# A change to a kernel

A Trainium2 kernel in raw Bass. Each change is traced through the code before it is run; then its result is given, and at the end why.

## The inputs

From the reference program:

~~~python
kernel_name = 'mk_gnn_preln_d4_gnn_r32_743ca8'
~~~

The reference program's inputs, by name, type and shape:

~~~text
x: float32 [625, 512]
src: int32 [20000]
dst: int32 [20000]
edge_type_10: int32 [20000]
edge_weight: float32 [20000]
node_vec1: float32 [625, 1]
L0_gnn_W1: float32 [512, 512]
L0_gnn_b1: float32 [512]
L0_gnn_W2: float32 [512, 512]
L0_gnn_b2: float32 [512]
L1_gnn_W1: float32 [512, 64]
L1_gnn_b1: float32 [64]
L1_gnn_W2: float32 [64, 512]
L1_gnn_b2: float32 [512]
L2_gnn_f_w1: float32 [64, 16]
L2_gnn_f_b1: float32 [16]
L2_gnn_f_w2: float32 [16, 16]
L2_gnn_f_b2: float32 [16]
L2_gnn_s1_w: float32 [4, 16, 512]
L2_gnn_s1_b: float32 [4, 512]
L2_gnn_b1_w: float32 [4, 16, 512]
L2_gnn_b1_b: float32 [4, 512]
L2_gnn_wq: float32 [4, 512, 512]
L2_gnn_bq: float32 [4, 512]
L2_gnn_wk: float32 [4, 512, 512]
L2_gnn_bk: float32 [4, 512]
L2_gnn_wv: float32 [4, 512, 512]
L2_gnn_bv: float32 [4, 512]
L2_gnn_wo: float32 [4, 512, 512]
L2_gnn_bo: float32 [4, 512]
L2_gnn_s2_w: float32 [4, 16, 512]
L2_gnn_s2_b: float32 [4, 512]
L2_gnn_b2_w: float32 [4, 16, 512]
L2_gnn_b2_b: float32 [4, 512]
L2_gnn_m_w1: float32 [4, 512, 512]
L2_gnn_m_b1: float32 [4, 512]
L2_gnn_m_w2: float32 [4, 512, 512]
L2_gnn_m_b2: float32 [4, 512]
L3_gnn_Wq: float32 [2, 512, 512]
L3_gnn_bq: float32 [2, 512]
L3_gnn_Wk: float32 [2, 512, 512]
L3_gnn_bk: float32 [2, 512]
L3_gnn_Wv: float32 [2, 512, 512]
L3_gnn_bv: float32 [2, 512]
L3_gnn_Ws: float32 [2, 512, 512]
L3_gnn_bs: float32 [2, 512]
L3_gnn_W1: float32 [512, 1024]
L3_gnn_b1: float32 [1024]
L3_gnn_W2: float32 [1024, 512]
L3_gnn_b2: float32 [512]
L3_gnn_ln_g: float32 [512]
L3_gnn_ln_b: float32 [512]
~~~

## The kernel

This version passes the check below. Parts that the changes do not touch are left out, as marked.

~~~python
from contextlib import ExitStack
import concourse.bass as bass
import numpy as np
from concourse import mybir
FP32, F32R = mybir.dt.float32, mybir.dt.float32r
BF16, FP16, I32 = mybir.dt.bfloat16, mybir.dt.float16, mybir.dt.int32
ALU = mybir.AluOpType
ACT = mybir.ActivationFunctionType
N, D, E = 625, 512, 20000
TILES, R = 5, 125
C = D // 128
H2 = 314
W = 2 * H2
SLOTS = 4
# ... lines 15 to 17 left out
BLOCKS, HEADS2 = 4, 4
LAYERS, HEADS3 = 2, 8
SCALE2, SCALE3 = float(np.sqrt(D // HEADS2)), float(np.sqrt(D // HEADS3))
# ... lines 21 to 24 left out
COND = 16
ET = E // R
CHUNKS = 5
CT = ET // CHUNKS
PACK = 4096.0
ROUND = 1.5 * 2 ** 23
class Jobs:
    def __init__(self, ring, names, times=1):
        self.filled, self.drained, counts = ring
        self.at = {n: (i % SLOTS, i // SLOTS) for i, n in enumerate(names)}
        assert len(self.at) == len(names)
        self.before = list(counts)
        self.uses = [sum(i % SLOTS == s for i in range(len(names))) for s in range(SLOTS)]
        counts[:] = [b + times * n for b, n in zip(counts, self.uses)]
    def count(self, name, it):
        s, k = self.at[name]
        return it * self.uses[s] + (self.before[s] + k)
    def wait_filled(self, eng, name, it=0):
        s = self.at[name][0]
        eng.wait_ge(self.filled[s], self.count(name, it) + 1)
        return s
    def wait_drained(self, eng, name, it=0):
        eng.wait_ge(self.drained[self.at[name][0]], self.count(name, it) + 1)
    def acquire(self, eng, name, it=0):
        n = self.count(name, it)
        if not isinstance(n, int) or n > 0:
            eng.wait_ge(self.drained[self.at[name][0]], n)
        return self.at[name][0]
class Steps:
    def __init__(self, sem, per_body=0):
        self.sem, self.per_body, self.n, self.it = sem, per_body, 0, 0
    def body(self, it):
        assert isinstance(it, int) and it == 0 or self.n in (0, self.per_body), (self.sem, self.n)
        self.it, self.n = it, 0
    def done(self, ins):
        ins.then_inc(self.sem, 1)
# ... lines 61 to 67 left out
def attention_jobs(heads, spot1, spot2):
    names = []
    for h in range(heads):
        for t in range(TILES):
            names.append(f"s{h}_{t}")
            u = h * TILES + t - LAG
            if u >= 0:
                names.append(f"t{u // TILES}_{u % TILES}")
            if u >= 0 and u % TILES == TILES - 1:
                names += spot1(h)
                names.append(f"pv{u // TILES}")
            if t == TILES - 2:
                names += spot2(h)
    for u in range(heads * TILES - LAG, heads * TILES):
        names.append(f"t{u // TILES}_{u % TILES}")
    return names + [f"pv{heads - 1}"]
def build(nc, a, out):
    sizes = dict(res=10240, mask=12576, w0=16384, w1=16384, w2=16384, yt=20480, qk=20096, v=20480,
                 p=12576, pt=25120, ot=20096, ws=8192, cond=2528, rows=6144, small=4096)
    origin, at = (nc.sbuf_base + 31) // 32 * 32, {}
    for name, size in sizes.items():
        at[name] = origin
        origin += size
    assert origin <= nc.sbuf_usable_end, (origin, nc.sbuf_usable_end)
    def sb(name, region, shape, dtype=FP32, skip=0):
        return nc.alloc_sbuf_tensor_at(name, shape, dtype, offset=at[region] + skip, align_bytes=16)
# ... lines 94 to 102 left out
    ps = [nc.alloc_psum_tensor(f"ps{s}", [128, 1024], FP32) for s in range(SLOTS)]
    def wide(s, p0=0, p1=128):
        return ps[s][p0:p1, :].rearrange("p (a b) -> p a b", a=2)[:, :, 0:H2]
    def blocks(s, n, p=128):
        return ps[s][0:p, 0:128 * n].rearrange("p (a b) -> p a b", a=n)[:, :, 0:R]
# ... lines 108 to 121 left out
    denom = small("denom", [R, SMALL_RING])
    rinv = small("rinv", [R, SMALL_RING])
    b0c = small("b0c", [128, C])
    bq2 = small("bq2", [128, BLOCKS * C])
    bk2 = small("bk2", [128, BLOCKS * C])
    bm2 = small("bm2", [128, BLOCKS * C])
    bq3 = small("bq3", [128, LAYERS * C])
    bk3 = small("bk3", [128, LAYERS * C])
    bs3 = small("bs3", [128, LAYERS * C])
    b1c3 = small("b1c3", [128, 2 * C])
    xn = sb("xn", "p", [R, 2, D])
    y1 = sb("y1", "p", [R, D], skip=2 * D * 4)
    y2 = sb("y2", "p", [R, 2, D], skip=3 * D * 4)
    vtmp = sb("vtmp", "ot", [R, 2, D])
    ftmp = sb("ftmp", "p", [128, 2, W])
    prob = sb("prob", "p", [R, RING_P, W])
    yt = pair("yt", "yt", [128, C, W])
    q = [pair(f"q{n}", "qk", [128, W], 2 * n * W * 4) for n in range(2)]
    k = [pair(f"k{n}", "qk", [128, W], (4 + 2 * n) * W * 4) for n in range(2)]
    v = pair("v", "v", [R, TILES, D])
    ht = pair("ht", "v", [128, C, W])
    pt = pair("pt", "pt", [R, TILES, W])
    ot = pair("ot", "ot", [128, C, W])
    rows = [sb(f"row{n}", "rows", [R, D], FP32, n * D * 4) for n in range(3)]
    cond = sb("cond", "cond", [128, W], F32R)
    ws_raw = sb("ws_raw", "ws", [128, 2, D])
    ws = sb("ws", "ws", [128, 2, D], F32R, 2 * D * 4)
    def sem(name):
        return nc.alloc_semaphore(name)
    def row(ap):
        return ap.rearrange("(a n) -> a n", a=1).to_broadcast([R, D])
# ... lines 153 to 173 stand in the diff
            ins = pe.transpose(ps[s][0:rows_out, 128 * b:128 * b + rows_in], source(b),
                               ident[0:rows_in, 0:rows_in])
        ins.then_inc(jobs.filled[s], 1)
    def t_slice(t):
        return slice(t * R, (t + 1) * R)
    def proj(weights, act):
        return (lambda c: (lambda i, kk: weights[i][:, kk, c * 128:(c + 1) * 128])), (lambda j, kk: act[j][:, kk, :])
    def split_weights(pool, steps, slot, split_sem, pieces=range(C), cols=D):
        for kk in pieces:
            own(pool)
            steps.done(pool.tensor_scalar(w[slot][0][:, kk, 0:cols], w_raw[slot][:, kk, 0:cols], 1.0, 1.0,
                                          ALU.mult, ALU.mult))
            steps.wait(pool)
            pool.tensor_tensor(w[slot][1][:, kk, 0:cols], w_raw[slot][:, kk, 0:cols],
                               w[slot][0][:, kk, 0:cols].bitcast(FP32), ALU.subtract).then_inc(split_sem, 1)
    def dve_stats(dve, steps, t, source, stats_done):
        steps.done(dve.bn_stats(stats[:, t, :], source))
        steps.wait(dve)
        own(dve)
        dve.bn_aggr(mv[:, t, :], stats[:, t, :]).then_inc(stats_done, 1)
    def pool_rstd(pool, steps, t, rstd_done):
        own(pool)
        steps.done(pool.tensor_scalar(rstd[:, t:t + 1], mv[:, t, 1:2], EPS, 1.0, ALU.add, ALU.mult))
        steps.wait(pool)
        steps.done(pool.tensor_tensor(rstd[:, t:t + 1], rstd[:, t:t + 1], neg_half[:, :], ALU.pow))
        steps.wait(pool)
        own(pool)
        pool.tensor_scalar(nmr[:, t:t + 1], mv[:, t, 0:1], rstd[:, t:t + 1], -1.0, ALU.mult,
                           ALU.mult).then_inc(rstd_done, 1)
    def act_hi(act, jobs, name, it, out_ap, in_ap, hi_done, bias=0.0):
        jobs.wait_filled(act, name, it)
        act.activation(out_ap, in_ap, ACT.Identity, bias=bias).then_inc(hi_done, 1)
    def pe_scores(pe, jobs, h, t, it, qs, ks, r0, r1):
        pe_wide(pe, jobs, f"s{h}_{t}", it, lambda i, kk: qs[i][r0:r1, t_slice(t)], lambda j, kk: ks[j][r0:r1, :], 1, R)
    def pe_prob_transposes(pe, jobs, u, it, units, scaled):
        pe.wait_ge(scaled, it * units + u + 1)
# ... lines 210 to 218 stand in the diff
        o = u % SMALL_RING
        own(dve)
        dve.tensor_tensor_reduce(out=halves(prob[:, u % RING_P, :]), in0=wide(s, 0, R),
                                 in1=halves(mask[:, u % TILES, :]), scale=-scale, scalar=1e20, op0=ALU.add,
                                 op1=ALU.min, accum_out=low[:, o:o + 1]).then_inc(jobs.drained[s], 1)
    def act_exp(act, jobs, u, it, exp_done):
        jobs.wait_drained(act, f"s{u // TILES}_{u % TILES}", it)
        o = u % SMALL_RING
        act.activation(prob[:, u % RING_P, :], prob[:, u % RING_P, :], ACT.Exp, bias=low[:, o:o + 1], scale=-1.0,
                       accum_out=denom[:, o:o + 1]).then_inc(exp_done, 1)
    def dve_inverse(dve, steps, u, it, units, exp_done, rinv_done):
        dve.wait_ge(exp_done, it * units + u + 1)
        o = u % SMALL_RING
        steps.done(dve.tensor_scalar(rinv[:, o:o + 1], denom[:, o:o + 1], 1e-16, None, ALU.add))
        steps.wait(dve)
        dve.reciprocal(rinv[:, o:o + 1], rinv[:, o:o + 1]).then_inc(rinv_done, 1)
    def pool_scale(pool, u, it, units, rinv_done, scaled):
        pool.wait_ge(rinv_done, it * units + u + 1)
        o = u % SMALL_RING
        own(pool)
        pool.tensor_scalar(prob[:, u % RING_P, :], prob[:, u % RING_P, :], rinv[:, o:o + 1], 1.0, ALU.mult,
                           ALU.mult).then_inc(scaled, 1)
    def pt_view(part, t):
        return pt[part][:, :, t_slice(t)]
    cnt = sb("cnt", "p", [R, TILES, W])
    ids = [sb(n, "rows", [R, ET], I32, skip) for n, skip in (("dst_i", 0), ("src_i", 640))]
    dstf = sb("dstf", "rows", [R, ET], FP32, 1280)
    srcf = sb("srcf", "rows", [R, ET], FP32, 1920)
    srcm = sb("srcm", "rows", [R, ET], FP32, 2560)
    srcv = sb("srcv", "rows", [R, ET], FP32, 3200)
    upper = sb("upper", "rows", [R, ET], FP32, 3840)
    node = sb("node", "qk", [R, W], FP16)
    OH = 4
    oh_d = sb("oh_d", "qk", [R, OH, W], BF16, 1280)
    oh_s = sb("oh_s", "qk", [R, OH, H2], BF16, 1280 + OH * W * 2)
    above = sb("above", "ws", [R, 2, H2])
    below = sb("below", "ws", [R, 2, H2], FP32, 2 * H2 * 4)
    quotient = sb("quotient", "cond", [R, H2])
    h_pair = pair("h", "yt", [R, TILES, D])
    def bank(n, cols=H2):
        return ps[n // 2][0:R, 512 * (n % 2):512 * (n % 2) + cols]
# ... lines 260 to 270 left out
    with nc.Block() as block:
        @block.sync
        def _(sp):
# ... lines 274 to 286 left out
        def _(pool):
# ... lines 288 to 300 left out
            def add(c):
                for m in range(TILES):
# ... lines 303 to 305 left out
                    pool.tensor_tensor(cnt[:, m, 0:H2], cnt[:, m, 0:H2], below[:, n % 2, :],
                                       ALU.add).then_inc(s_added, 1)
                    pool.tensor_tensor(cnt[:, m, H2:W], cnt[:, m, H2:W], above[:, n % 2, :],
# ... lines 309 to 319 left out
        def _(dve):
# ... lines 321 to 325 left out
            steps.done(dve.tensor_scalar(upper[:], srcf[:], float(H2), None, ALU.is_ge))
            steps.wait(dve)
            dve.tensor_scalar(srcv[:], upper[:], PACK - 1, 1.0, ALU.mult, ALU.add).then_inc(s_idf, 1)
            dve.scalar_tensor_tensor(out=srcm[:], in0=upper[:], scalar=-float(H2), in1=srcf[:], op0=ALU.mult,
# ... lines 330 to 332 left out
            def onehots(tile, o, first):
# ... lines 334 to 337 left out
                dve.tensor_scalar(oh_s[:, o, :], node[:, 0:H2], srcm[:, bass.ds(tile, 1)],
# ... lines 339 to 372 left out
        def _(act):
# ... lines 374 to 381 left out
        def _(pe):
            def edge_tile(c, tile, o, start, stop):
                pe.wait_ge(s_oh, 2 * tile + 2)
                for m in range(TILES):
                    ins = pe.matmul(bank((c * TILES + m) % 8), oh_d[:, o, t_slice(m)], oh_s[:, o, :], start=start,
                                    stop=stop)
                ins.then_inc(s_ohu, 1)
                return ins
            for c in range(CHUNKS):
# ... lines 391 to 397 left out
                for o in range(OH):
                    ins = edge_tile(c, c * CT + CT - OH + o, o, False, o == OH - 1)
                pe.wait_ge(s_ohu, (c + 1) * CT)
                pe.sem_inc(s_cf, 1)
    bi = pair("bi", "pt", [R, TILES, W])
# ... lines 403 to 405 left out
    def ai(part, t):
        return ai_hi[:, t, :] if part == 0 else ai_lo[:, t, :] if t < 3 else ai_lo2[:, t - 3, :]
# ... lines 408 to 412 left out
    r_sum = sb("r_sum", "pt", [R, TILES, HID], FP32, 8 * W * 4)
# ... lines 414 to 422 left out
    noise = sb("noise", "pt", [64, W])
    phase = sb("phase", "pt", [64, W], FP32, W * 4)
    turns = sb("turns", "pt", [64, W], I32, 2 * W * 4)
    angle = sb("angle", "pt", [64, W], FP32, 3 * W * 4)
    emb = sb("emb", "pt", [64, W], FP32, 4 * W * 4)
    pre = sb("pre", "pt", [COND, W], FP32, 5 * W * 4)
    sig = sb("sig", "pt", [COND, W], FP32, 6 * W * 4)
    cond_hi = sb("cond_hi", "pt", [128, W], F32R, 7 * W * 4)
    CONST = 8 * W * 4 + TILES * HID * 4
    act1 = sb("act1", "pt", [32, W], FP32, CONST)
    f_w1 = sb("f_w1", "pt", [64, COND], FP32, CONST + W * 4)
    f_w2 = sb("f_w2", "pt", [COND + 1, 128], FP32, CONST + W * 4 + 64)
    f_b1 = sb("f_b1", "pt", [COND, 1], FP32, CONST + W * 4 + 592)
    freq = sb("freq", "pt", [64, 1], FP32, CONST + W * 4 + 624)
    quarter = sb("quarter", "pt", [64, 1], FP32, CONST + W * 4 + 656)
    shift = sb("shift", "pt", [64, 1], FP32, CONST + W * 4 + 688)
# ... lines 439 to 441 left out
    tail = ["o0", "o1", "c1", "o2", "o3", "y0", "o4", "y1", "r", "y2", "y3", "y4", "c2", "ga"]
# ... lines 443 to 445 left out
    jobs = Jobs(ring, names)
    s_hi, s_ai, s_relu, s_fd = sem("g_hi"), sem("g_ai_split"), sem("g_relu"), sem("g_f_split")
# ... lines 448 to 471 left out
    def split_ws(pool, steps):
        own(pool)
# ... lines 474 to 482 left out
    with nc.Block() as block:
        @block.sync
        def _(sp):
# ... lines 486 to 521 left out
        def _(pool):
# ... lines 523 to 528 left out
            pool.memset(bi[0][:, :, N:W].bitcast(FP32), 0.0).then_inc(s_pad, 1)
            pool.memset(bi[1][:, :, N:W].bitcast(FP32), 0.0).then_inc(s_pad, 1)
# ... lines 531 to 548 left out
            for count, tile, value in ((1, f_w2, 0.0), (2, act1, 1.0)):
                pool.memset(tile[:], value).then_inc(s_k, 1)
                pool.wait_ge(s_k, count)
            for quad in range(2):
                part = slice(32 * quad, 32 * quad + 32)
                steps.done(pool.iota(freq[part, :], [[0, 1]], base=1, channel_multiplier=1,
                                     allow_small_or_imprecise_dtypes=True))
                steps.done(pool.memset(quarter[part, :], 0.25 * quad))
                steps.done(pool.memset(shift[part, :], float(np.pi / 2) * quad))
# ... lines 558 to 573 left out
            for part in yt:
                steps.done(pool.memset(part[:, :, N:W].bitcast(FP32), 0.0))
# ... lines 576 to 580 left out
            for part in pt:
                steps.done(pool.memset(part[:, :, N:W].bitcast(FP32), 0.0))
            steps.wait(pool)
        @block.scalar
        def _(act):
# ... lines 586 to 589 left out
            for t in range(TILES):
# ... lines 591 to 593 left out
                act.activation(bi[0][:, t, 0:N].rearrange("p (a b) -> p a b", a=TILES), blocks(s, TILES, R),
                               ACT.Copy).then_inc(s_hi, 1)
            for c in range(C):
                s = jobs.at[f"g{c}"][0]
# ... lines 598 to 600 left out
            for c in range(C):
                s = jobs.wait_filled(act, f"f{c}")
                if c >= 2:
                    act.wait_ge(s_fd, c - 1)
# ... lines 605 to 614 left out
            for t in range(TILES + 1):
# ... lines 616 to 619 left out
                if t > 0:
                    s = jobs.at[f"y{t - 1}"][0]
# ... lines 622 to 625 left out
            s = jobs.at["ga"][0]
# ... lines 627 to 632 left out
        def _(dve):
            steps = Steps(s_vg)
            hi = 0
            def lo(name, out_ap, in_ap, hi_ap):
# ... lines 637 to 639 left out
                s = jobs.at[name][0]
                dve.tensor_tensor(out_ap, in_ap(s), hi_ap.bitcast(FP32), ALU.subtract).then_inc(jobs.drained[s], 1)
# ... lines 642 to 684 left out
            for t in range(TILES):
                five = lambda ap: ap[:, t, 0:N].rearrange("p (a b) -> p a b", a=TILES)
                lo(f"b{t}", five(bi[1]), lambda s: blocks(s, TILES, R), five(bi[0]))
# ... lines 688 to 691 left out
            for c in range(C):
# ... lines 693 to 695 left out
                dve.tensor_tensor(ft[1][:, c, :], rtmp[:, c % 2, :], ft[0][:, c, :].bitcast(FP32),
                                  ALU.subtract).then_inc(s_fd, 1)
# ... lines 698 to 701 left out
            def residual(name, t):
                s = jobs.wait_filled(dve, name)
                dve.tensor_tensor(x[:, t, :], ps[s][0:R, 0:D], x[:, t, :], ALU.add).then_inc(jobs.drained[s], 1)
# ... lines 705 to 708 left out
                jobs.wait_drained(dve, f"o{t}")
                dve_stats(dve, steps, t, x[:, t, :], s_st)
                if t > 2:
                    lo_y(t - 3)
            for t in range(2, TILES):
                lo_y(t)
                if t == 3:
                    act_one()
            s = jobs.wait_filled(dve, "r")
            dve.wait_ge(s_r1, 16)
            dve.wait_ge(s_pad, 6)
            dve.tensor_tensor(r_sum[:], ps[s][0:R, 0:TILES * HID].rearrange("p (a b) -> p a b", a=TILES),
                              b1row[:].rearrange("p (a b) -> p a b", a=1).to_broadcast([R, TILES, HID]),
                              ALU.add).then_inc(jobs.drained[s], 1)
            jobs.wait_drained(dve, "r")
            steps.done(dve.tensor_scalar(r_act[:], r_sum[:], 0.0, None, ALU.max))
            steps.wait(dve)
            steps.done(dve.tensor_copy(r_nat[0][:, :, 0:HID], r_act[:]))
            steps.wait(dve)
            dve.tensor_tensor(r_nat[1][:, :, 0:HID], r_act[:], r_nat[0][:, :, 0:HID].bitcast(FP32),
                              ALU.subtract).then_inc(s_r, 1)
            lo("ga", halves(gt[1][:]), wide, halves(gt[0][:]))
            dve.wait_ge(s_c2, 2)
            s = jobs.at["c2"][0]
            dve.tensor_tensor(halves(cond[64:128, :]), wide(s, 64, 128), halves(cond_hi[64:128, :].bitcast(FP32)),
                              ALU.subtract).then_inc(jobs.drained[s], 1)
            for t in range(TILES):
                residual(f"p{t}", t)
                jobs.wait_drained(dve, f"p{t}")
                dve_stats(dve, steps, t, x[:, t, :], s_st)
        @block.tensor
# ... lines 740 to 754 stand in the diff
                    cols = slice(half * H2, half * H2 + H2)
                    if name == "c1":
                        ins = pe.matmul(ps[s][0:COND, 512 * half:512 * half + H2], f_w1[:], emb[:, cols], start=True,
                                        stop=True)
                    else:
                        ins = pe.matmul(ps[s][:, 512 * half:512 * half + H2], f_w2[:], act1[0:COND + 1, cols],
                                        start=True, stop=True)
                ins.then_inc(jobs.filled[s], 1)
            def r_tile(t):
                jobs.wait_drained(pe, f"y{t}")
                return matmul3(pe, ps[r_slot][0:R, t * HID:(t + 1) * HID], lambda i, kk: ht1[i][:, kk, t_slice(t)],
                               lambda j, kk: w_l1[1 + j][:, kk * HID:(kk + 1) * HID], C)
            for name in tail[:-1]:
# ... lines 768 to 774 stand in the diff
                    if t >= 2:
                        r_tile(t - 1)
                elif name == "r":
                    pe.wait_ge(s_w2, 1)
                    r_slot = jobs.acquire(pe, "r")
                    r_tile(0)
                elif name == "c1":
                    pe.wait_ge(s_sin, 1)
                    condition(name)
                else:
                    r_tile(TILES - 1).then_inc(jobs.filled[r_slot], 1)
                    pe.wait_ge(s_a1, 1)
                    pe.wait_ge(s_fw, 12 * 16)
                    condition(name)
            pe.wait_ge(s_r, 1)
            pe.wait_ge(s_ai, TILES)
            pe_wide(pe, jobs, "ga", 0, lambda i, kk: r_nat[i][:, kk, :], ai, TILES)
            jobs.wait_drained(pe, "ga")
            for t in range(TILES):
                pe_natural(pe, jobs, f"p{t}", 0, lambda i, kk: gt[i][:, t_slice(t)],
# ... lines 795 to 809 stand in the diff
    s_hi, s_st, s_rs, s_hn = sem("m_hi"), sem("m_stats"), sem("m_rstd"), sem("m_norm")
    s_ex, s_ri, s_sc = sem("m_exp"), sem("m_inverse"), sem("m_scaled")
    s_vh, s_vd, s_fd, s_xb = sem("m_v_hi"), sem("m_v_split"), sem("m_f_split"), sem("m_bias_added")
    s_pm, s_vm, s_xb2, s_w2h = sem("m_pool_steps"), sem("m_dve_steps"), sem("m_bias2_added"), sem("m_w2_hi")
    POOL_STEPS, DVE_STEPS = 2 * 2 * TILES + 6 + 5 * C, 2 * (2 * TILES) + UNITS + C + 0
    def body(eng, run, last_differs):
        n = BLOCKS - 1 if last_differs else BLOCKS
        with eng.Fori(0, n) as it:
            run(it, True)
        if last_differs:
            run(BLOCKS - 1, False)
    with nc.Block() as block:
        @block.sync
        def _(sp):
            for n, name in enumerate(("L2_gnn_bv", "L2_gnn_bo", "L2_gnn_m_b2")):
                load_row(sp, n, name, 0)
            def run(it, more):
                jobs.wait_filled(sp, f"v{TILES - 1}", it)
                load_w(sp, 0, "L2_gnn_wo", it, s_wl2)
                if more:
                    jobs.wait_drained(sp, f"v{TILES - 1}", it)
                    load_row(sp, 0, "L2_gnn_bv", it + 1)
                sp.wait_ge(s_wss, it * 4 + 2)
                load_ws(sp, 2, it)
                if more:
                    sp.wait_ge(s_xb, it * TILES + TILES)
                    load_row(sp, 1, "L2_gnn_bo", it + 1)
                jobs.wait_filled(sp, f"q{HEADS2 - 1}", it)
                load_w(sp, 1, "L2_gnn_m_w1", it, s_wl2)
                jobs.wait_filled(sp, f"k{HEADS2 - 1}", it)
                load_w(sp, 2, "L2_gnn_m_w2", it, s_wl2)
                if more:
# ... lines 842 to 853 left out
        def _(pool):
            steps = Steps(s_pm, POOL_STEPS)
            def run(it, more):
# ... lines 857 to 869 left out
                for u in range(UNITS):
# ... lines 871 to 873 left out
                    if u == 6:
                        jobs.wait_filled(pool, f"n1_{TILES - 1}", it)
# ... lines 876 to 882 left out
                    pool.wait_ge(s_st, it * 2 * TILES + TILES + t + 1)
                    pool_rstd(pool, steps, t, s_rs)
                if more:
                    jobs.wait_filled(pool, f"n2_{TILES - 1}", it)
                    pool.wait_ge(s_wsl, (it * 2 + 3) * WS_DMAS * 16)
                    split_ws(pool, steps)
                    weights(0, 3)
                    steps.end()
            body(pool, run, True)
        def modulate(dve, steps, it, name, t, norm_index):
            s = jobs.wait_filled(dve, name, it)
            dve.wait_ge(s_hn, it * 2 * TILES + norm_index * TILES + t + 1)
            if t > 0:
                jobs.wait_drained(dve, f"{name[:3]}{t - 1}", it)
            steps.done(dve.tensor_tensor(y1[:], xn[:, t % 2, :], ps[s][0:R, 0:D], ALU.mult))
            steps.wait(dve)
            dve.tensor_tensor(y2[:, t % 2, :], y1[:], ps[s][0:R, D:2 * D], ALU.add).then_inc(jobs.drained[s], 1)
        @block.vector
        def _(dve):
            first = Steps(sem("m_dve_first"))
            for t in range(TILES):
                dve_stats(dve, first, t, res[:, t, :], s_st)
            steps = Steps(s_vm, DVE_STEPS)
            def run(it, more):
                steps.body(it)
                def wait_hi(name):
                    dve.wait_ge(s_hi, it * len(hi_index) + hi_index[name] + 1)
                    return jobs.at[name][0]
                def prob_lo(name):
                    if name:
                        t = int(name[3])
                        s = wait_hi(name)
# ... lines 915 to 921 stand in the diff
                    if kind == "n":
                        modulate(dve, steps, it, name, int(name[3]), int(name[1]) - 1)
                    elif kind == "a":
                        t = int(name[3])
                        s = wait_hi(name)
                        dve.tensor_tensor(yt[1][:, :, t_slice(t)], blocks(s, C), yt[0][:, :, t_slice(t)].bitcast(FP32),
                                          ALU.subtract).then_inc(jobs.drained[s], 1)
                    elif kind == "v":
                        t = int(name[1])
                        s = jobs.wait_filled(dve, name, it)
                        dve.wait_ge(s_rows[0], it * 16 + 16)
                        if t >= 2:
                            dve.wait_ge(s_vd, it * TILES + t - 1)
                        dve.tensor_tensor(vtmp[:, t % 2, :], ps[s][0:R, 0:D], rows[0][:], ALU.add).then_inc(jobs.drained[s], 1)
                        if t > 0:
                            v_lo(dve, it, t - 1)
                        if t == TILES - 1:
                            v_lo(dve, it, t)
                    elif kind in "qk":
                        h = int(name[1])
                        s = wait_hi(name)
                        buf, bias = (q, bq2) if kind == "q" else (k, bk2)
                        dve.scalar_tensor_tensor(out=halves(buf[h % 2][1][:]), in0=wide(s),
                                                 scalar=bias[:, bass.ds(it * C + h, 1)],
                                                 in1=halves(buf[h % 2][0][:]).bitcast(FP32), op0=ALU.add,
                                                 op1=ALU.subtract).then_inc(jobs.drained[s], 1)
                    elif kind == "s":
                        u = int(name[1]) * TILES + int(name[3])
                        dve_scores(dve, jobs, u, it, 1 / SCALE2)
                        if u > 0:
                            dve_inverse(dve, steps, u - 1, it, UNITS, s_ex, s_ri)
                        held = prob_lo(held)
# ... lines 954 to 962 left out
                    elif kind == "o":
                        t = int(name[1])
                        dve.wait_ge(s_xb, it * TILES + t + 1)
                        residual(dve, steps, it, name, t)
                for c in range(C):
                    dve.wait_ge(s_w2h, it * C + c + 1)
                    dve.tensor_tensor(w[2][1][:, c, :], w_raw[2][:, c, :], w[2][0][:, c, :].bitcast(FP32),
                                      ALU.subtract).then_inc(s_wsp[2], 1)
                    for t in range(c, TILES, C):
                        dve.wait_ge(s_hn, it * 2 * TILES + 2 * TILES)
                        dve.wait_ge(s_rows[2], it * 16 + 16)
                        dve.tensor_tensor(res[:, t, :], res[:, t, :], rows[2][:], ALU.add).then_inc(s_xb2, 1)
                    jobs.wait_drained(dve, f"f{c}", it)
                    steps.done(dve.tensor_copy(ht[0][:, c, :], ftmp[:, c % 2, :]))
                    steps.wait(dve)
                    dve.tensor_tensor(ht[1][:, c, :], ftmp[:, c % 2, :], ht[0][:, c, :].bitcast(FP32),
                                      ALU.subtract).then_inc(s_fd, 1)
                for t in range(TILES):
                    dve.wait_ge(s_xb2, it * TILES + TILES)
                    residual(dve, steps, it, f"p{t}", t)
                steps.end()
            def v_lo(dve, it, t):
                dve.wait_ge(s_vh, it * TILES + t + 1)
                dve.tensor_tensor(v[1][:, t, :], vtmp[:, t % 2, :], v[0][:, t, :].bitcast(FP32),
                                  ALU.subtract).then_inc(s_vd, 1)
            def residual(dve, steps, it, name, t):
                s = jobs.wait_filled(dve, name, it)
                dve.tensor_tensor(res[:, t, :], ps[s][0:R, 0:D], res[:, t, :], ALU.add).then_inc(jobs.drained[s], 1)
                jobs.wait_drained(dve, name, it)
                dve_stats(dve, steps, t, res[:, t, :], s_st)
            body(dve, run, False)
# ... lines 994 to 1000 stand in the diff
                        t, first = int(name[3]), name[1] == "1"
                        index = 0 if first else TILES
                        act.wait_ge(s_rs, it * 2 * TILES + index + t + 1)
                        if t >= 2:
                            jobs.wait_drained(act, f"{name[:3]}{t - 2}", it)
                        act.activation(xn[:, t % 2, :], res[:, t, :], ACT.Identity, bias=nmr[:, t:t + 1],
                                       scale=rstd[:, t:t + 1]).then_inc(s_hn, 1)
                    elif kind == "a":
                        act_hi(act, jobs, name, it, yt[0][:, :, t_slice(int(name[3]))], blocks(s, C), s_hi)
                    elif kind == "v":
                        t = int(name[1])
                        jobs.wait_drained(act, name, it)
                        act.wait_ge(s_xs, TILES * 16)
                        act.activation(v[0][:, t, :], vtmp[:, t % 2, :], ACT.Copy).then_inc(s_vh, 1)
                    elif kind in "qk":
                        h = int(name[1])
                        buf, bias = (q, bq2) if kind == "q" else (k, bk2)
                        act_hi(act, jobs, name, it, halves(buf[h % 2][0][:]), wide(s), s_hi, bias[:, bass.ds(it * C + h, 1)])
                    elif kind == "s":
                        act_exp(act, jobs, int(name[1]) * TILES + int(name[3]), it, s_ex)
                    elif kind == "t":
                        act_hi(act, jobs, name, it, pt_view(0, int(name[3])), blocks(s, TILES, R), s_hi)
                    elif kind == "p":
                        act_hi(act, jobs, name, it, halves(ot[0][:, int(name[2]), :]), wide(s), s_hi)
                for c in range(C):
                    act.wait_ge(s_wl2[2], it * 32 + 32)
                    act.activation(w[2][0][:, c, :], w_raw[2][:, c, :], ACT.Copy).then_inc(s_w2h, 1)
                    s = jobs.wait_filled(act, f"f{c}", it)
                    if c >= 2:
                        act.wait_ge(s_fd, it * C + c - 1)
                    act.activation(halves(ftmp[:, c % 2, :]), wide(s), ACT.Relu,
                                   bias=bm2[:, bass.ds(it * C + c, 1)]).then_inc(jobs.drained[s], 1)
            body(act, run, False)
        @block.tensor
        def _(pe):
            def weights_ready(n, it, which):
                pe.wait_ge(s_wsp[n], it * 2 * C + which * C)
            def run(it, more):
                lhs_q, rhs_y = proj(w[1], yt)
                lhs_k, _ = proj(w[2], yt)
                for name in names:
                    kind = name[0]
                    if kind == "n":
                        t = int(name[3])
                        pe.wait_ge(s_wss, it * 4 + 2 * int(name[1]))
                        s = jobs.acquire(pe, name, it)
                        for n in range(2):
                            ins = pe.matmul(ps[s][0:R, D * n:D * n + D], cond[:, t_slice(t)], ws[:, n, :], start=True,
                                            stop=True)
                        ins.then_inc(jobs.filled[s], 1)
                    elif kind == "a":
                        t = int(name[3])
                        jobs.wait_drained(pe, f"n{name[1:]}", it)
                        pe_transposes(pe, jobs, name, it, lambda b: y2[:, t % 2, b * 128:(b + 1) * 128], C, R, 128)
                    elif kind == "v":
                        t = int(name[1])
                        if t == 0:
                            weights_ready(0, it, 1)
                        jobs.wait_drained(pe, f"a1_{t}", it)
                        pe_natural(pe, jobs, name, it, lambda i, kk: yt[i][:, kk, t_slice(t)],
                                   lambda j, kk: w[0][j][:, kk, :], C)
                    elif kind in "qk":
                        h = int(name[1])
                        if h == 0:
                            weights_ready(1 if kind == "q" else 2, it, 1)
                        pe_wide(pe, jobs, name, it, (lhs_q if kind == "q" else lhs_k)(h), rhs_y, C)
                    elif kind == "s":
                        h, t = int(name[1]), int(name[3])
                        if t == 0:
                            jobs.wait_drained(pe, f"q{h}", it)
                            jobs.wait_drained(pe, f"k{h}", it)
                        pe_scores(pe, jobs, h, t, it, q[h % 2], k[h % 2], 0, 128)
                    elif kind == "t":
                        pe_prob_transposes(pe, jobs, int(name[1]) * TILES + int(name[3]), it, UNITS, s_sc)
                    elif name[:2] == "pv":
                        h = int(name[2])
                        if h == 0:
                            pe.wait_ge(s_vd, it * TILES + TILES)
                        pe_values(pe, jobs, h, h, it)
# ... lines 1080 to 1102 stand in the diff
    enc = sb("enc", "ot", [128, C, W])
    acc = sb("acc", "ot", [128, C, W], FP32, C * W * 4)
    jobs = Jobs(ring, [f"a{t}" for t in range(TILES)])
    s_x, s_st, s_rs, s_hn, s_sum = sem("e_x_loaded"), sem("e_stats"), sem("e_rstd"), sem("e_norm"), sem("e_sum")
    s_hi, s_enc, s_pad, s_sp = sem("e_hi"), sem("e_enc"), sem("e_pads"), sem("e_spilled")
    s_pe_, s_ve_ = sem("e_pool_steps"), sem("e_dve_steps")
    s_wl3 = [sem(f"l3_w{n}_loaded") for n in range(3)]
    s_wsp3 = [sem(f"l3_w{n}_split") for n in range(3)]
    s_mask, s_row3 = sem("mask_loaded"), [sem(f"l3_row{n}_loaded") for n in range(3)]
    def load_row3(sp, n, src):
        sp.dma_start(rows[n][:], src).then_inc(s_row3[n], 16)
    with nc.Block() as block:
        @block.sync
        def _(sp):
            sp.dma_start(x[:], x_spill).then_inc(s_x, 16)
            for n, name in enumerate(("L3_gnn_Wv", "L3_gnn_Wq", "L3_gnn_Wk")):
                load_w(sp, n, name, 0, s_wl3)
            sp.dma_start(mask[:], mask_spill).then_inc(s_mask, 16)
            load_row3(sp, 0, block_of("L3_gnn_bv", 0).to_broadcast([R, D]))
            sp.wait_ge(s_sum, TILES)
            sp.dma_start(x_spill, x[:]).then_inc(s_sp, 16)
            sp.wait_ge(s_sp, 16)
        @block.gpsimd
        def _(pool):
            steps = Steps(s_pe_)
            pool.memset(enc[:, :, N:W], 0.0).then_inc(s_pad, 1)
            for t in range(TILES):
                pool.wait_ge(s_st, t + 1)
                pool_rstd(pool, steps, t, s_rs)
            pool.wait_ge(s_wl3[0], 16)
            split_weights(pool, steps, 0, s_wsp3[0])
        @block.vector
        def _(dve):
# ... lines 1136 to 1141 left out
            for t in range(TILES):
                dve.wait_ge(s_hi, t + 1)
                s = jobs.at[f"a{t}"][0]
# ... lines 1145 to 1147 left out
        def _(act):
# ... lines 1149 to 1157 left out
        def _(pe):
# ... lines 1159 to 1165 left out
    names = [f"v{t}" for t in range(TILES)] + ["q0", "k0"] + attention_jobs(HEADS3, spot1, spot2)
    jobs = Jobs(ring, names, LAYERS)
    UNITS3 = HEADS3 * TILES
    hi_index3 = {n: i for i, n in enumerate(n for n in names if n[0] in "qkt")}
    into_acc = {c: [n for n in names if n in (f"w{c}", f"pv{2 * c}", f"pv{2 * c + 1}")] for c in range(C)}
# ... lines 1171 to 1182 left out
    with nc.Block() as block:
        @block.sync
        def _(sp):
# ... lines 1186 to 1208 left out
        def _(pool):
# ... lines 1210 to 1228 left out
        def _(dve):
            steps = Steps(s_vt, UNITS3)
            dve.sem_inc(s_xt, 1)
            def run(it):
                steps.body(it)
                def wait_hi(name):
                    dve.wait_ge(s_hi, it * len(hi_index3) + hi_index3[name] + 1)
                    return jobs.at[name][0]
# ... lines 1237 to 1247 left out
                for name in names:
# ... lines 1249 to 1251 left out
                    if kind == "v":
# ... lines 1253 to 1257 left out
                        dve.tensor_tensor(xn[:, t % 2, :], ps[s][0:R, 0:D], rows[0][:], ALU.add).then_inc(jobs.drained[s], 1)
# ... lines 1259 to 1282 left out
                    else:
# ... lines 1284 to 1287 left out
                        before = into_acc[c][:into_acc[c].index(name)]
# ... lines 1289 to 1304 left out
        def _(act):
            def run(it):
# ... lines 1307 to 1309 left out
                for name in names:
                    kind = name[0]
                    s = jobs.at[name][0]
# ... lines 1313 to 1331 left out
        def _(pe):
            def run(it):
                pe.wait_ge(s_xt, it * C + 1)
                ops = {n: proj(w[slot], yt) for n, slot in (("q", 1), ("k", 2), ("w", 0))}
                for name in names:
                    kind = name[0]
                    if kind == "v":
# ... lines 1339 to 1341 left out
                        pe_natural(pe, jobs, name, it, lambda i, kk: yt[i][:, kk, t_slice(t)],
                                   lambda j, kk: w[0][j][:, kk, :], C)
                    elif kind in "qkw":
# ... lines 1345 to 1349 left out
                        lhs, rhs = ops[kind]
                        pe_wide(pe, jobs, name, it, lhs(c), rhs, C)
# ... lines 1352 to 1366 left out
    z = sb("z", "pt", [R, TILES, D])
    nrm = sb("nrm", "pt", [R, TILES, D], FP32, TILES * D * 4)
# ... lines 1369 to 1372 left out
    jobs = Jobs(ring, names)
    s_st, s_rs, s_hn, s_hi, s_fd = sem("d_stats"), sem("d_rstd"), sem("d_norm"), sem("d_hi"), sem("d_f_split")
    s_pd, s_vd_, s_n, s_nb, s_xo = sem("d_pool_steps"), sem("d_dve_steps"), sem("d_affine"), sem("d_bias_added"), sem("d_xo_loaded")
    s_xs, s_o, s_out = sem("d_residual"), sem("d_result"), sem("d_stored")
    def lo_t(dve, t):
        dve.wait_ge(s_hi, t + 1)
        s = jobs.at[f"a{t}"][0]
        dve.tensor_tensor(yt[1][:, :, t_slice(t)], blocks(s, C), yt[0][:, :, t_slice(t)].bitcast(FP32),
                          ALU.subtract).then_inc(jobs.drained[s], 1)
    def hi_t(act, t):
        s = jobs.at[f"a{t}"][0]
        act_hi(act, jobs, f"a{t}", 0, yt[0][:, :, t_slice(t)], blocks(s, C), s_hi)
    with nc.Block() as block:
        @block.sync
        def _(sp):
# ... lines 1388 to 1398 left out
        def _(pool):
# ... lines 1400 to 1415 left out
        def _(dve):
            steps = Steps(s_vd_)
            def affine(t, n, out_ap):
# ... lines 1419 to 1423 left out
                dve.tensor_tensor(out_ap, y1[:], rows[2][:], ALU.add).then_inc(s_n, 1)
# ... lines 1425 to 1434 left out
            for c in range(2 * C):
# ... lines 1436 to 1438 left out
                dve.tensor_tensor(ut[1][:, c, :], ftmp[:, c % 2, :], ut[0][:, c, :].bitcast(FP32),
                                  ALU.subtract).then_inc(s_fd, 1)
# ... lines 1441 to 1445 left out
            for t in range(TILES):
                s = jobs.wait_filled(dve, f"p{t}")
                dve.tensor_tensor(z[:, t, :], ps[s][0:R, 0:D], nrm[:, t, :], ALU.add).then_inc(jobs.drained[s], 1)
# ... lines 1449 to 1458 left out
        def _(act):
            for t in range(TILES):
                s = jobs.wait_filled(act, f"n{t}")
                act.activation(z[:, t, :], ps[s][0:R, 0:D], ACT.Copy).then_inc(jobs.drained[s], 1)
# ... lines 1463 to 1473 left out
            for c in range(2 * C):
                s = jobs.wait_filled(act, f"f{c}")
                if c >= 2:
                    act.wait_ge(s_fd, c - 1)
# ... lines 1478 to 1482 left out
        def _(pe):
# ... lines 1484 to 1489 left out
            for c in range(2 * C):
                if c % C == 0:
                    pe.wait_ge(s_wsp3[1 + c // C], C * (LAYERS + 1))
                lhs, rhs = proj(w[1 + c // C], yt)
                pe_wide(pe, jobs, f"f{c}", 0, lhs(c % C), rhs, C)
            pe.wait_ge(s_fd, 2 * C)
            pe.wait_ge(s_wsp3[0], C * (2 * LAYERS + 1))
            pe.wait_ge(s_wsp3[1], C * (LAYERS + 2))
            for t in range(TILES):
                pe_natural(pe, jobs, f"p{t}", 0, lambda i, kk: ut[i][:, kk, t_slice(t)],
                           lambda j, kk: w[kk // C][j][:, kk % C, :], 2 * C)
STOP = 2
def dump(nc, out, t):
    s = nc.alloc_semaphore("dump")
    with nc.Block() as block:
        @block.sync
        def _(sp):
# ... lines 1507 to 1527 left out
~~~

## The check

Each version is built for the chip and then run in the instruction-level simulator with its race detector on. The run must end, and the outputs must be finite and agree with the reference within bounds. A version can fail by a data race, a semaphore race, a deadlock, NaN or inf, wrong values, a read of memory that it has not written, or a refusal by the build. The simulator fills memory that was never written with NaN and refuses most reads of bytes that still belong to an earlier tile. The race detector takes semaphore waits and drains, with what follows from them, as order. Queue order serves between TensorE's matmuls and transposes, except in the row-tile case below; on another engine it does not order a compute instruction's write after an earlier compute instruction's read, whatever the distance. It also counts as data races, when nothing orders them, two engines on one PSUM bank and 32-partition quadrant, reads included; two matmuls from different row tiles of one tiling mode into one bank and quadrant; and two Pool instructions in which different Q7 cores both read or both write the same 16 partitions, the cores being counted from each operand's start partition. A wait on an engine's compute instruction covers its earlier compute instructions. Most reads of SBUF or PSUM bytes last written under another tensor's name are refused, padding included.

## Change 1, to the kernel above

~~~diff
--- before.py
+++ after.py
@@ -153,21 +153,24 @@
     s_own = sem("waits_of_their_own")
     def own(eng):
         eng.sem_inc(s_own, 1)
-    def matmul3(pe, out_ap, lhs, rhs, count, last=None):
+    def matmul3(pe, out_ap, lhs, rhs, count, ready=None):
         for kk in range(count):
+            if ready:
+                ready(kk)
             for n, (i, j) in enumerate(PASSES):
                 ins = pe.matmul(out_ap, lhs(i, kk), rhs(j, kk), start=kk == 0 and n == 0,
                                 stop=kk == count - 1 and n == 2)
         return ins
-    def pe_wide(pe, jobs, name, it, lhs, rhs, count, m=128):
+    def pe_wide(pe, jobs, name, it, lhs, rhs, count, m=128, ready=None, parts=(0, 1)):
+        s = jobs.acquire(pe, name, it) if 0 in parts else jobs.at[name][0]
+        for half in parts:
+            ins = matmul3(pe, ps[s][0:m, 512 * half:512 * half + H2], lhs,
+                          lambda j, kk: rhs(j, kk)[:, H2 * half:H2 * half + H2], count, None if half else ready)
+        if 1 in parts:
+            ins.then_inc(jobs.filled[s], 1)
+    def pe_natural(pe, jobs, name, it, lhs, rhs, count, ready=None):
         s = jobs.acquire(pe, name, it)
-        for half in range(2):
-            ins = matmul3(pe, ps[s][0:m, 512 * half:512 * half + H2], lhs,
-                          lambda j, kk: rhs(j, kk)[:, H2 * half:H2 * half + H2], count)
-        ins.then_inc(jobs.filled[s], 1)
-    def pe_natural(pe, jobs, name, it, lhs, rhs, count):
-        s = jobs.acquire(pe, name, it)
-        matmul3(pe, ps[s][0:R, 0:D], lhs, rhs, count).then_inc(jobs.filled[s], 1)
+        matmul3(pe, ps[s][0:R, 0:D], lhs, rhs, count, ready).then_inc(jobs.filled[s], 1)
     def pe_transposes(pe, jobs, name, it, source, count, rows_in, rows_out):
         s = jobs.acquire(pe, name, it)
         for b in range(count):
@@ -210,9 +213,9 @@
         pe_transposes(pe, jobs, f"t{u // TILES}_{u % TILES}", it,
                       lambda b: prob[:, u % RING_P, b * R:(b + 1) * R], TILES, R, R)
     def pe_values(pe, jobs, h, c, it):
-        jobs.wait_drained(pe, f"t{h}_{TILES - 1}", it)
         pe_wide(pe, jobs, f"pv{h}", it, lambda i, kk: v[i][:, kk, c * 128:(c + 1) * 128],
-                lambda j, kk: pt[j][:, kk, :], TILES)
+                lambda j, kk: pt[j][:, kk, :], TILES,
+                ready=lambda t: jobs.wait_drained(pe, f"t{h}_{t}", it))
     def dve_scores(dve, jobs, u, it, scale):
         name = f"s{u // TILES}_{u % TILES}"
         s = jobs.wait_filled(dve, name, it)
@@ -740,15 +743,14 @@
         def _(pe):
             for t in range(TILES):
                 pe_transposes(pe, jobs, f"b{t}", 0, lambda b: cnt[:, b, t_slice(t)], TILES, R, R)
-            jobs.wait_drained(pe, f"b{TILES - 1}")
             for c in range(C):
                 pe_wide(pe, jobs, f"g{c}", 0, lambda i, kk: h_pair[i][:, kk, c * 128:(c + 1) * 128],
-                        lambda j, kk: bi[j][:, kk, :], TILES)
-            jobs.wait_drained(pe, f"g{C - 1}")
+                        lambda j, kk: bi[j][:, kk, :], TILES,
+                        ready=None if c else lambda kk: jobs.wait_drained(pe, f"b{kk}"))
             lhs, rhs = proj(w[0], agg)
             for c in range(C):
-                pe_wide(pe, jobs, f"f{c}", 0, lhs(c), rhs, C)
-            pe.wait_ge(s_fd, C)
+                pe_wide(pe, jobs, f"f{c}", 0, lhs(c), rhs, C,
+                        ready=None if c else lambda kk: jobs.wait_drained(pe, f"g{kk}"))
             def condition(name):
                 s = jobs.acquire(pe, name)
                 for half in range(2):
@@ -768,7 +770,8 @@
                 t = int(name[1]) if name != "r" else 0
                 if name[0] == "o":
                     pe_natural(pe, jobs, name, 0, lambda i, kk: ft[i][:, kk, t_slice(t)],
-                               lambda j, kk: w[1][j][:, kk, :], C)
+                               lambda j, kk: w[1][j][:, kk, :], C,
+                               None if t else lambda kk: pe.wait_ge(s_fd, kk + 1))
                 elif name[0] == "y":
                     pe.wait_ge(s_hn, TILES + t + 1)
                     pe_transposes(pe, jobs, name, 0, lambda b: res[:, t, b * 128:(b + 1) * 128], C, R, 128)
@@ -795,15 +798,14 @@
                            lambda j, kk: w_l1[1 + j][:, W2COL:W2COL + D], 1)
     if STOP == 3:
         return dump(nc, out, res)
-    names = ["n1_0", "a1_0"]
-    for t in range(1, TILES):
-        names += [f"n1_{t}", f"a1_{t}", f"v{t - 1}"]
-    names += [f"v{TILES - 1}", "q0", "k0"]
+    names = ["n1_0", "n1_1", "a1_0", "n1_2", "a1_1", "v0", "n1_3", "a1_2", "v1", "n1_4", "a1_3", "v2", "a1_4", "v3", "v4"]
+    names += ["q0", "k0"]
     attn = attention_jobs(HEADS2, lambda h: [f"q{h + 1}"] if h + 1 < HEADS2 else [],
                           lambda h: ["q1", "k1"] if h == 0 else [f"k{h + 1}"] if h + 1 < HEADS2 else [])
     names += attn
-    ln2 = ["o0", "o1", "o2", "n2_0", "a2_0", "o3", "n2_1", "a2_1", "o4", "n2_2", "a2_2", "n2_3", "a2_3", "n2_4", "a2_4"]
-    names += ln2 + [f"f{c}" for c in range(C)] + [f"p{t}" for t in range(TILES)]
+    ln2 = ["o0", "o1", "n2_0", "o2", "n2_1", "a2_0", "o3", "n2_2", "a2_1", "o4", "n2_3", "a2_2", "n2_4"]
+    names += ln2 + ["f0", "f1", "a2_3", "a2_4", "f2", "f3"] + [f"p{t}" for t in range(TILES)]
+    before_p = [n for n in names if n[0] != "f" and n not in {f"p{t}" for t in range(TILES)}]
     jobs = Jobs(ring, names, BLOCKS)
     UNITS = HEADS2 * TILES
     hi_index = {n: i for i, n in enumerate(n for n in names if n[0] in "aqkt" or n[:2] == "pv")}
@@ -915,7 +917,7 @@
                         dve.tensor_tensor(pt_view(1, t), blocks(s, TILES, R), pt_view(0, t).bitcast(FP32),
                                           ALU.subtract).then_inc(jobs.drained[s], 1)
                 held = None
-                for name in names[:names.index("f0")]:
+                for name in before_p:
                     kind = name[0]
                     if kind != "s":
                         held = prob_lo(held)
@@ -994,7 +996,7 @@
         @block.scalar
         def _(act):
             def run(it, more):
-                for name in names[:names.index("f0")]:
+                for name in before_p:
                     kind = name[0]
                     s = jobs.at[name][0]
                     if kind == "n":
@@ -1080,23 +1082,27 @@
                     elif kind == "o":
                         t = int(name[1])
                         if t == 0:
-                            jobs.wait_drained(pe, f"pv{HEADS2 - 1}", it)
                             weights_ready(0, it, 2)
                         pe_natural(pe, jobs, name, it, lambda i, kk: ot[i][:, kk, t_slice(t)],
-                                   lambda j, kk: w[0][j][:, kk, :], C)
+                                   lambda j, kk: w[0][j][:, kk, :], C,
+                                   None if t else lambda kk: jobs.wait_drained(pe, f"pv{kk}", it))
                     elif kind == "f":
                         c = int(name[1])
                         if c == 0:
+                            jobs.wait_drained(pe, "a2_2", it)
+                            weights_ready(1, it, 2)
+                        if c == 2:
                             jobs.wait_drained(pe, f"a2_{TILES - 1}", it)
-                            weights_ready(1, it, 2)
-                        pe_wide(pe, jobs, name, it, lhs_q(c), rhs_y, C)
+                            for early in range(2):
+                                pe_wide(pe, jobs, f"f{early}", it, lhs_q(early), rhs_y, C, parts=(1,))
+                        pe_wide(pe, jobs, name, it, lhs_q(c), rhs_y, C, parts=(0,) if c < 2 else (0, 1))
                     else:
                         t = int(name[1])
                         if t == 0:
-                            pe.wait_ge(s_fd, it * C + C)
                             weights_ready(2, it, 2)
                         pe_natural(pe, jobs, name, it, lambda i, kk: ht[i][:, kk, t_slice(t)],
-                                   lambda j, kk: w[2][j][:, kk, :], C)
+                                   lambda j, kk: w[2][j][:, kk, :], C,
+                                   None if t else lambda kk: pe.wait_ge(s_fd, it * C + kk + 1))
             body(pe, run, False)
     if STOP == 4:
         return dump(nc, out, res)
~~~

### Trace

1. Hunks in order.
   - `matmul3`, `pe_wide`, `pe_natural`: gain `ready(kk)`, called before each kk step. `pe_wide` gains `parts`; only half 0 gets `ready`, and `filled` is incremented only with part 1.
   - `pe_values`: the wait for `t{h}_4` becomes waits for `t{h}_0` to `t{h}_4`, one before each kk. It touches `pt`, `v` and the pv slot.
   - Graph block: `b4` becomes `b{kk}`, `g3` becomes `g{kk}`, and `s_fd` C becomes kk+1 (buffers `bi`, `agg`, `ft`).
   - `names`: n1 and n2 jobs move one place earlier. `a2_3`, `a2_4` move behind `f0`, `f1`. `before_p` replaces the prefix on DVE and ACT.
   - PE in the four-block part: `pv{kk}` waits for `o0`, split halves for `f0`/`f1`, and kk-wise `s_fd` for `p0`.

2. Split `f0`/`f1`: slots. The end of the order is `o4, n2_3, a2_2, n2_4, f0, f1, a2_3, a2_4, f2, f3, p0...`. With SLOTS 4, `f0` takes the slot of `o4`, `f1` that of `n2_3`, `a2_3` that of `a2_2` and `a2_4` that of `n2_4`; `f2` returns to the slot of `f0`. Could `f2` wait on an `f0` that was never filled? At c == 2, PE issues `pe_wide(... parts=(1,))` for both early jobs before it acquires `f2`, so `f0` is filled and ACT can drain it. No cycle there.

3. Split `f0`/`f1`: data. Part 0 reads `yt` columns 0:314. `a2_0`, `a2_1`, `a2_2` write 0:375, and `wait_drained(pe, "a2_2")` covers the earlier DVE subtractions; each of those followed its ACT write through `s_hi`. `a2_3` and `a2_4` write 375:625, disjoint from 0:314. Part 1 reads 314:628 after `a2_4`. Halves are separate PSUM banks (offset 512 fp32), each with its own start flag. The Trainium skill's PSUM page confines `first_mm` clearing to one 2 KiB bank, so neither half clears the other's bits.

4. Does ACT overwrite `xn`/`y1` through `ftmp` too early? `ftmp` takes bytes 0:5024 of region `p`, over `xn` and part of `y1`. ACT writes it after `wait_filled(act, "f0")`. That fill comes with part 1, after `a2_4` drained, hence after the DVE `modulate` of `n2_4`. Closed.

5. Is the `y2` double buffer safe with n jobs running ahead? `modulate` of `n2_2` overwrites `y2[:, 0]`, read by `a2_0`. PE order is `n2_0, o2, n2_1, a2_0, o3, n2_2`, so `filled` of `n2_2` follows the transposes of `a2_0`. Middle trip: `n2_3` follows `a2_1`; last: `n2_4` follows `a2_2`. The n1 list has the same distances. `xn` is held by `wait_drained(act, n_{t-2})`. `y1` is held by the wait on job t-1.

6. Counts: `hi_index` follows `names`, and ACT and DVE walk `before_p` in that same order; removing f and p names drops no hi job. Stats order `o0`..`o4` and the number of steps are unchanged. DVE at `n2_0` needs only the stats of `o0`. Closed.

7. Graph block. DVE writes `five(bi[1])`, that is `ap[:, t, 0:N]`, the entire row t. The g matmul reads `bi[j][:, kk, :]`, so `b{kk}` is exactly the producer for step kk. Pads at 625:628 are read only in half 1, after the `b4` wait. `ft[1][:, c, :]` is written per c and `s_fd` at kk+1 covers index kk. The `agg` writes and any wait for `w[0]` are in left-out lines, so nothing is concluded on those.

8. `o0` and `p0`. `ot[0][:, int(name[2]), :]` is written per head and read per kk, with `pv{kk}` waited first. `ht[..][:, c, :]` is written per c, with `s_fd` at kk+1. Both have the kk index as the written index.

9. `pe_values`. Is kk the written index of `pt` as well? The transpose of unit (h,t) makes five blocks b from `prob[:, u % RING_P, b * R:(b + 1) * R]`. ACT stores them with `pt_view(0, t)`, and `pt_view` is `pt[part][:, :, t_slice(t)]`. Job `t{h}_t` therefore fills columns 125t:125t+125 of all five rows b. The matmul at kk reads `pt[j][:, kk, 0:314]` in half 0. It needs columns from t = 0, 1 and 2 already at kk = 0, while `ready(0)` waits only for `t{h}_0`. Written index and waited index differ, unlike steps 7 and 8.

10. Does something else order `t{h}_1` and `t{h}_2` before kk = 0? The acquire waits for the job four places earlier. For head 0 the end is typically `t0_3, s, t0_4, q1, pv0`, so the acquire waits on `t0_3` and DVE order covers 0 to 2. Half 1 starts after `ready(4)`, so it is covered too. This head can close.

11. The last head has no `spot1` entry: `lambda h: [f"q{h + 1}"] if h + 1 < HEADS2 else []`. `pv3` follows `t3_4` directly. LAG is in a left-out line.
    - LAG 3 or 4: `t3_1, t3_2, t3_3, t3_4, pv3`. The acquire waits for `t3_1` only.
    - LAG 2: `s3_4, t3_2, t3_3, t3_4, pv3`. The acquire waits for `s3_4`, which DVE handles before `t3_2`.
    - LAG 1: `t3_2, s3_4, t3_3, t3_4, pv3`. The acquire would cover `t3_2`.
    
    Only LAG 1 escapes. A `prob` ring of 5 (12576 bytes over 2512) suggests a longer lag.

12. Could the PE wait before `t3_4` cover it? It waits `s_sc` for unit 19, from Pool, from `s_ri`, from the DVE inverse of unit 19. That inverse depends on `exp` of unit 19, which ACT runs at `s3_4`, ahead of its `t3_2` copy when LAG is 2 or more. The DVE placement of the last inverse is left out. Nothing in the chain needs `t3_2` evacuated, and the held `prob_lo` runs later still.

13. Consequence at kk = 0 and 1 of half 0 in `pv3`: PE reads `pt[0]` and `pt[1]` columns 250:314 while ACT (`act_hi`) and DVE (`prob_lo`) write columns 250:375 for `t3_2`. `ready(2)` arrives only after those six matmuls. The removed line `jobs.wait_drained(pe, f"t{h}_{TILES - 1}", it)` was the order. The layer-3 attention lacks a spot before its last pv in the same way if its left-out `spot1` returns nothing there.

14. Weighing. The reordering, the split f jobs and the kk-wise waits on `bi`, `ft`, `ot`, `ht` hold. `pt` is filled by column tile and waited on as if filled by row. The first exposed place is `pv3` of block 0, an unordered read after write between PE and ACT/DVE. The detector should report it before stale probabilities reach an output. The unseen LAG and last-inverse placement leave some doubt.

Verdict before the run: it fails with a data race (chance of passing: 8 in 100).

### Result

The version failed with a data race.

~~~text
RaceCondition: Single-core race (core 0)
READ(pt_hi_98) without proper synchronization with prior op WRITE(pt_hi_98) which is Activation instruction #123, but this READ is only synchronized with Activation instructions through #122.
Prior Instruction I-4559 : ACT Activation wait:S[slot3_filled]>=R[Activation_tmp_4556] out=[dt.float32r@pt_hi_98_set+250:[[3140, 125], [628, 5], [1, 125]]] in=[dt.float32@ps3_set:[[1024, 125], [128, 5], [1, 125]], 0, 1, 0] func=ActivationFunctionType.Identity  update:S[m_hi]++1
Current Instruction I-5504 :  PE Matmult wait:S[slot0_drained]>=R[PE_tmp_5485] out=[dt.float32@ps2_set:[[1024, 128], [1, 314]]] in=[dt.float32r@pt_hi_98_set:[[3140, 125], [1, 314]], dt.float32r@v_hi_94_set+384:[[2560, 125], [1, 128]]] start_tensor_calc=True stop_tensor_calc=False tile_size=(128, 128) tile_position=(0, 0) 
~~~

## Trying a fix

Steps 9 to 13 found it. The ACT write at `pt_hi_98`+250 from `ps3` is `t3_2`; the PE read, columns 0:314 with v offset 384 into `ps2`, is `pv3` at kk 0. Half 0 must wait for `t{h}_2`, half 1 for `t{h}_4`.

~~~diff
--- before.py
+++ after.py
@@ -214,7 +214,8 @@
                       lambda b: prob[:, u % RING_P, b * R:(b + 1) * R], TILES, R, R)
     def pe_values(pe, jobs, h, c, it):
-        pe_wide(pe, jobs, f"pv{h}", it, lambda i, kk: v[i][:, kk, c * 128:(c + 1) * 128],
-                lambda j, kk: pt[j][:, kk, :], TILES,
-                ready=lambda t: jobs.wait_drained(pe, f"t{h}_{t}", it))
+        for half, t in ((0, 2), (1, TILES - 1)):
+            jobs.wait_drained(pe, f"t{h}_{t}", it)
+            pe_wide(pe, jobs, f"pv{h}", it, lambda i, kk: v[i][:, kk, c * 128:(c + 1) * 128],
+                    lambda j, kk: pt[j][:, kk, :], TILES, parts=(half,))
     def dve_scores(dve, jobs, u, it, scale):
         name = f"s{u // TILES}_{u % TILES}"
~~~

Columns 0:314 come from tiles 0 to 2, and the DVE drain of `t{h}_2` follows their ACT and DVE writes; `t{h}_4` covers the rest before half 1. Both jobs precede `pv{h}` in the order, so no cycle appears, and `filled` still rises once, with part 1. The main doubt is a second fault in the reordered or split jobs, or in left-out lines of the graph block, which the first report may have hidden. Chance of passing: 85 in 100.

The patched version passed the check.

The run confirms the two waits and the split halves of `pe_values`, with the rest of the change in place; it was not run on a chip. This cures the fault and adds no surplus order: columns 0:314 need tiles 0 to 2, columns 314:628 tiles 2 to 4. It gives up only the waits per kk step there. A layer-3 call is mended only if its left-out lines use this helper.

## Why change 1 failed

The deciding rule comes from the code: `pt_view` writes `pt[part][:, :, t_slice(t)]`, so one transpose job fills 125 columns in all five rows, while a matmul step reads one row across a whole half. Before the change, the wait on `t{h}_{TILES - 1}` protected every row. A wait on DVE's drain also carries ACT's write through `s_hi`.

A chip would be exposed too. The Trainium skill's architecture page calls unsynced concurrent access a real hazard, and stale probabilities could be multiplied; not run.

The trace in hindsight. Step 9 decided it; steps 11 and 13 located the exposed head. Step 10 is false in "t0_4, q1, pv0": `spot1(h)` is called with h = 1 there, giving `q2`; the job four back is still `t0_3`, so its closure holds. Step 11 is false in its reason and step 13 in its condition on `spot1`: the last pv comes from `return names + [f"pv{heads - 1}"]`, which calls no `spot1` whatever the lambda returns. The empty list for h = 3 falls before `pv2`; with a LAG of 3 the acquire of `t2_4` has already waited for `t2_2` there. That `pv3` follows `t3_4` directly still holds. Steps 11 and 12 rested on the left-out LAG and on the unseen last inverse. The slots in the message fit a LAG of 3 and settle the first doubt; the reported race shows that no other wait covered the read. Step 1 is inexact in "one place earlier": `n1_2` to `n1_4`, `n2_1` and `n2_2` move two places. Step 5 is inexact in "the same distances": `n1_2` directly follows `a1_0`, while `o3` stands between `a2_0` and `n2_2`; each n job still follows the a job that it must, so its closure holds. The possible second fault in layer 3 is not confirmed by the failing run; its PE lines are left out.

To carry over. When one wait for the last producer is split into a wait per contraction step, check that the producer fills the axis the step indexes; if it fills column tiles, wait for every tile that the half's columns touch. Also check the last head, where no filler job lets the slot's acquire cover the gap.
